# A change to a kernel

A Trainium2 kernel in raw Bass. Each change is traced through the code before it is run; then its result is given, and at the end why.

## The inputs

From the reference program:

~~~python
kernel_name = 'mk_flamingo_gated_d1_seqx_r4_bc7f53'
~~~

The reference program's inputs, by name, type and shape:

~~~text
x: float32 [64, 128, 256]
ctx_1024: float32 [64, 128, 256]
g_xattn: float32 [1]
g_ffn: float32 [1]
L0_xattn_Wq: float32 [256, 256]
L0_xattn_bq: float32 [256]
L0_xattn_Wk: float32 [256, 256]
L0_xattn_bk: float32 [256]
L0_xattn_Wv: float32 [256, 256]
L0_xattn_bv: float32 [256]
L0_xattn_Wo: float32 [256, 256]
L0_xattn_bo: float32 [256]
L0_ffn_w_g: float32 [8, 256]
L0_ffn_c_fc: float32 [8, 256, 1024]
L0_ffn_c_proj: float32 [8, 1024, 256]
~~~

## The kernel

This version passes the check below. Parts that the changes do not touch are left out, as marked.

~~~python
from contextlib import ExitStack
import concourse.bass as bass
from concourse import mybir
F32 = mybir.dt.float32
F32R = mybir.dt.float32r
F16 = mybir.dt.float16
BF16 = mybir.dt.bfloat16
I32 = mybir.dt.int32
ALU = mybir.AluOpType
ACT = mybir.ActivationFunctionType
AX = mybir.AxisListType.X
P = 128
B, S, D = 64, 128, 256
N = B * S
HD, W = 16, 16
DC = D // P
GB = 4
GT = GB * S
NGROUP = B // GB
# ... lines 20 to 26 left out
E, TOPK, F = 8, 2, 1024
# ... lines 28 to 41 left out
WS = 64.0
WA = 16.0
NEG = -1.0e30
C_ID, C_BAND, C_VM, C_TRI, C_ONE = 0, 128, 128 + 512, 128 + 512 + 4, 128 + 512 + 4 + 128
# ... lines 46 to 48 left out
C_E8 = C_TOK + TOPK * B
# ... lines 50 to 54 left out
C_COLR = C_COL + TOPK * B
C_END = C_COLR + TOPK * B
def cnt(k, r, per=1):
    return k * (8 * per) + (r + 1) * per
def gcnt(k, r, per=1):
    return k * (2 * per) + (r // 4 + 1) * per
def build_kernel(nc, x, ctxT, gx, gf, wqT, bq, wkT, bk, wvT, bv, bvP, woP, bo, wgT, w1, w2, consts, out):
    ctx = ExitStack()
    with ctx:
        def sb(name, shape, dt=F32):
            return ctx.enter_context(nc.sbuf_tensor(name, shape, dt))
        def sem(name):
            return ctx.enter_context(nc.semaphore(name))
        xn_rows = nc.dram_tensor("xn_rows", [N + TRASH, DX], F32, kind="Internal").ap()
        w_split = nc.dram_tensor("w_split", [E, P, 2, CE], F16, kind="Internal").ap()
        cst = sb("cst", [P, C_END])
        ident = cst[:, C_ID:C_ID + P]
# ... lines 72 to 76 left out
        logits = sb("logits", [P, B, E])
        att = ctx.enter_context(ExitStack())
        def sa(name, shape, dt=F32):
            return att.enter_context(nc.sbuf_tensor(name, shape, dt))
# ... lines 81 to 86 left out
        ps_m = pa("ps_m", [P, 512])
        w_raw = sa("w_raw", [P, 3, DC, D])
        w_hl = sa("w_hl", [P, 3, 2, DC, D], F16)
        wo_sb = sa("wo_sb", [P, 2, D])
        wg_sb = sa("wg_sb", [P, DC, E])
# ... lines 92 to 97 left out
        gx_s = sa("gx_s", [P, 1])
        xg = sa("xg", [P, 2, GB, D])
        cg = sa("cg", [P, 2, DC, GT])
        c_hl = sa("c_hl", [P, 2, DC, GT], F16)
        xn = sa("xn", [P, GB, D])
        xT_hl = sa("xT_hl", [P, 2, DC, GT], F16)
        stat = sa("stat", [P, GB, 6])
        mv = sa("mv", [P, GB, 2])
        rstd = sa("rstd", [P, GB])
        full = sa("full", [P, DC, GT])
        xb = sa("xb", [P, 2, GB, D])
        q_hl = sa("q_hl", [P, 2, DC, GT], F16)
        qd = sa("qd", [P, 2, 2, DC, GT // QB, V4, QB], F16)
        kT = sa("kT", [P, 2, 2, DC, GB, KS], F16)
        vw = sa("vw", [P, 2, 2, 2, GB, D], F16)
        mx = sa("mx", [P, 16])
        es = sa("es", [P, 2, 16, SLOT])
        esum = sa("esum", [P, 16])
        rinv = sa("rinv", [P, 2, 4, 2])
        pT = sa("pT", [P, 2, 8, P], F16)
        osb = sa("osb", [P, 16, HD])
        oT = sa("oT", [P, 2, 4, QB])
        x1 = sa("x1", [P, 2, D])
        stat2 = sa("stat2", [P, 6])
# ... lines 122 to 128 stand in the diff
        eps_t = sa("eps_t", [P, GB])
        zrow = sa("zrow", [P, DX])
        mr, shift = sa("mr", [P, GB]), sa("shift", [P, GB])
        mr2, shift2 = sa("mr2", [P, 1]), sa("shift2", [P, 1])
        wp_raw = sa("wp_raw", [P, WR, PIECE])
        wp_s = sa("wp_s", [P, 2, 2, PIECE], F16)
        const_in, weights_in, bias_in = sem("const_in"), sem("weights_in"), sem("bias_in")
        wo_in = sem("wo_in")
        init_dve, init_pool, init_act = sem("init_dve"), sem("init_pool"), sem("init_act")
        x_in = [sem(f"x_in{i}") for i in range(2)]
        c_in = [sem(f"c_in{i}") for i in range(2)]
        dve_ln = sem("dve_ln")
        xn_done, xT_ps, xT_hi, xT_lo = sem("xn_done"), sem("xT_ps"), sem("xT_hi"), sem("xT_lo")
        c_hi, c_lo, xb_done = sem("c_hi"), sem("c_lo"), sem("xb_done")
        q_ps, q_hi, q_lo, qd_zero, qd_first = sem("q_ps"), sem("q_hi"), sem("q_lo"), sem("qd_zero"), sem("qd_first")
        qd_in = [sem(f"qd_in{i}") for i in range(2)]
        pads, bias_ps, bias_sum = sem("pads"), sem("bias_ps"), sem("bias_sum")
        k_ps, k_hi, k_lo = sem("k_ps"), sem("k_hi"), sem("k_lo")
        v_ps, v_hi, v_lo = sem("v_ps"), sem("v_hi"), sem("v_lo")
        v_shift = [sem(f"v_shift{i}") for i in range(2)]
        s_ps, mx_done, s_sub, e_done = sem("s_ps"), sem("mx_done"), sem("s_sub"), sem("e_done")
        sum_done = sem("sum_done")
# ... lines 151 to 157 stand in the diff
        full_done = sem("full_done")
        var_done, var2_done = sem("var_done"), sem("var2_done")
        rstd_done, rstd2_done = sem("rstd_done"), sem("rstd2_done")
        mr_done, mr2_done = sem("mr_done"), sem("mr2_done")
        shift_done, shift2_done = sem("shift_done"), sem("shift2_done")
        wp_in = [sem(f"wp_in{i}") for i in range(WR)]
        wp_out = [sem(f"wp_out{i}") for i in range(2)]
        wp_step, wp_done, wp_hi = sem("wp_step"), sem("wp_done"), sem("wp_hi")
        x_g = x.rearrange("(g b s) d -> g s b d", b=GB, s=S)
        c_g = ctxT.rearrange("(c p) (g t) -> g p c t", p=P, t=GT)
        def isint(k):
# ... lines 169 to 175 stand in the diff
        def first(g):
            return -1 if g == 1 else 2 if g == 2 else 4 * g - 7
        def at(r, lag):
            return [4 * g for g in range(1, NGROUP) if first(g) + lag == r]
        def fcnt(r, part):
            return 2 * (r // 4) + (0 if part == 0 else 1)
        def before_scores(r, lag):
            return [r + lag] if r % 4 == (-lag) % 4 and 4 <= r + lag < B else []
        w1_flat = w1.rearrange("e p c f -> e p (c f)")
        w2_flat = w2.rearrange("e p c d -> e p (c d)")
        def piece_of(k, r):
            e, m = k + r // NPIECE, r % NPIECE
            half = DC * F // PIECE
            src = w1_flat if m < half else w2_flat
            if isint(e):
                return src[e, :, (m % half) * PIECE:(m % half + 1) * PIECE], w_split[e, :, :, m * PIECE:(m + 1) * PIECE]
            return (src[bass.ds(e, 1), :, (m % half) * PIECE:(m % half + 1) * PIECE].rearrange("a p n -> p (a n)"),
                    w_split[bass.ds(e, 1), :, :, m * PIECE:(m + 1) * PIECE].rearrange("a p h n -> p (a h) n"))
        block = att.enter_context(nc.Block())
        @block.sync
        def _(sp):
            sp.dma_start(xg[:, 0], x_g[0]).then_inc(x_in[0], 16)
            sp.dma_start(cst[:, :], consts).then_inc(const_in, 16)
            for n, w in enumerate((wqT, wkT, wvT)):
# ... lines 200 to 208 left out
            sp.dma_start(wo_sb[:, :, :], woP).then_inc(wo_in, 16)
            sp.dma_start(wg_sb[:, :, :], wgT.rearrange("(c p) e -> p c e", p=P)).then_inc(wo_in, 16)
# ... lines 211 to 231 left out
                        rows = slice(64 * half + 16 * v, 64 * half + 16 * v + 16)
                        sp.dma_start(qd[rows, g, :, :, :, v].rearrange("p a c n s -> p (a c n) s"),
                                     q_hl[rows, :, :, :].rearrange("p a c (n s) -> p (a c n) s", s=QB)).then_inc(qd_in[g], 16)
            def load_x(k, r):
                g, nxt = (r // 4) % 2, r // 4 + 2
                if nxt < NGROUP:
                    sp.wait_ge(xn_done, gcnt(k, r))
                    sp.wait_ge(xb_done, gcnt(k, r))
                    sp.dma_start(xg[:, g], x_g[nxt]).then_inc(x_in[g], 16)
            def load_c(k, r):
                g, nxt = (r // 4) % 2, r // 4 + 2
                if nxt < NGROUP:
                    sp.wait_ge(c_hi, gcnt(k, r))
                    sp.wait_ge(c_lo, gcnt(k, r))
                    sp.dma_start(cg[:, g], c_g[nxt]).then_inc(c_in[g], 16)
            load_c(0, 0)
            sp.wait_ge(qd_zero, 1)
            sp.wait_ge(init_dve, 3)
            shift_v(0, 0)
            load_x(0, 0)
            def step(k, r):
                if valid(k, r, 2):
                    sp.wait_ge(wp_done, cnt(k, r - 2))
                    sp.dma_start(piece_of(k, r - 2)[1], wp_s[:, r % 2]).then_inc(wp_out[r % 2], 16)
# ... lines 256 to 261 stand in the diff
                    sp.wait_ge(x1_done, cnt(k, r - 2))
                    sp.dma_start(out[bass.ds(row, S), :], x1[:, b]).then_inc(x1_out[b], 16)
                    sp.wait_ge(xn2_done, cnt(k, r - 2))
                    sp.dma_start(xn_rows[bass.ds(row, S), 0:D], xn2[:, b]).then_inc(xn2_out[b], 16)
                for base in at(r, 2):
                    heads_of_q(k, base)
                for base in at(r, 4):
                    shift_v(k, base)
                for base in before_scores(r, 3):
                    load_x(k, base)
# ... lines 272 to 277 stand in the diff
                sp.wait_ge(xn2_out[b], 16 * (B // 2))
            for n in range(WR):
                sp.wait_ge(wp_in[n], 16 * ((B + WR - 1 - n) // WR))
            sp.wait_ge(zero_out, 32)
            for g in range(2):
                sp.wait_ge(x_in[g], 16 * (NGROUP // 2))
                sp.wait_ge(c_in[g], 16 * (NGROUP // 2))
                sp.wait_ge(qd_in[g], 128 * (NGROUP // 2 - 1 + g))
        @block.gpsimd
        def _(pool):
            pool.memset(zrow[:, :], 0.0).then_inc(init_pool, 1)
            pool.memset(mhalf[:, :], -0.5)
            pool.memset(eps_t[:, :], EPS)
            pool.memset(es[:, :, :, :], 0.0).then_inc(init_pool, 1)
            pool.wait_ge(init_pool, 2)
            def split_c(k, r):
                g = (r // 4) % 2
                pool.wait_ge(c_hi, gcnt(k, r))
                pool.tensor_tensor(c_hl[:, 1], cg[:, g], c_hl[:, 0], ALU.subtract).then_inc(c_lo, 1)
            def add_xb(k, r):
                g = (r // 4) % 2
                pool.wait_ge(x_in[g], 16 * (k + r // 8 + 1))
                pool.tensor_tensor(xb[:, g], xg[:, g], gbo[:, :].unsqueeze(1).to_broadcast([P, GB, D]), ALU.add).then_inc(xb_done, 1)
            def low_part(k, r, part):
                g = (r // 4) % 2
                pool.wait_ge(full_done, fcnt(r, part))
                if part == 0:
                    pool.tensor_tensor(xT_hl[:, 1], full[:, :, :], xT_hl[:, 0], ALU.subtract).then_inc(xT_lo, 1)
                if part == 3:
                    pool.tensor_tensor(vw[:, g, 1, 1], full[:, :, :].rearrange("p a (b d) -> p (a b) d", d=D), vw[:, g, 1, 0],
                                       ALU.subtract).then_inc(v_lo, 1)
            def rstd_in(k, r):
                pool.wait_ge(dve_ln, gcnt(k, r, 2))
                pool.tensor_tensor(var_e[:, :], mv[:, :, 1], eps_t[:, :], ALU.add).then_inc(var_done, 1)
                pool.wait_ge(var_done, gcnt(k, r))
                if not isint(k) or r >= 4:
                    pool.wait_ge(xn_done, gcnt(k, r - 4))
                pool.tensor_tensor(rstd[:, :], var_e[:, :], mhalf[:, 0:GB], ALU.pow).then_inc(rstd_done, 1)
                pool.wait_ge(rstd_done, gcnt(k, r))
                pool.tensor_tensor(mr[:, :], mv[:, :, 0], rstd[:, :], ALU.mult).then_inc(mr_done, 1)
                pool.wait_ge(mr_done, gcnt(k, r))
                pool.tensor_tensor(shift[:, :], zrow[:, 0:GB], mr[:, :], ALU.subtract).then_inc(shift_done, 1)
            def low_piece(k, r):
                b = r % 2
                pool.wait_ge(wp_hi, cnt(k, r))
                if not isint(k) or r >= 2:
                    pool.wait_ge(wp_out[b], 16 * (4 * k + r // 2))
                pool.tensor_tensor(wp_s[:, b, 1], wp_raw[:, r % WR], wp_s[:, b, 0], ALU.subtract).then_inc(wp_done, 1)
            rstd_in(0, 0)
            split_c(0, 0)
            rstd_in(0, 4)
            pool.wait_ge(init_act, 2)
            pool.tensor_scalar(gx_s[:, :], gtanh[:, 0:1], 1.0 / WA, None, ALU.mult)
            low_part(0, 0, 3)
            pool.wait_ge(bias_sum, 1)
            pool.tensor_scalar(gbo[:, :], gbo[:, :], gtanh[:, 0:1], None, ALU.mult).then_inc(init_pool, 1)
# ... lines 334 to 340 stand in the diff
                    pool.wait_ge(st2_done, cnt(k, r - 2, 2))
                    pool.tensor_tensor(var_e2[:, :], mv2[:, 1:2], eps_t[:, 0:1], ALU.add).then_inc(var2_done, 1)
                    pool.wait_ge(var2_done, cnt(k, r - 2))
                    if valid(k, r, 3):
                        pool.wait_ge(xn2_done, cnt(k, r - 3))
                    pool.tensor_tensor(rstd2[:, :], var_e2[:, :], mhalf[:, 0:1], ALU.pow).then_inc(rstd2_done, 1)
                    pool.wait_ge(rstd2_done, cnt(k, r - 2))
                    pool.tensor_tensor(mr2[:, :], mv2[:, 0:1], rstd2[:, :], ALU.mult).then_inc(mr2_done, 1)
                    pool.wait_ge(mr2_done, cnt(k, r - 2))
                    pool.tensor_tensor(shift2[:, :], zrow[:, 0:1], mr2[:, :], ALU.subtract).then_inc(shift2_done, 1)
                for base in at(r, 3):
                    low_part(k, base, 3)
                for base in at(r, 0):
                    low_part(k, base, 0)
                for base in at(r, 1):
                    split_c(k, base)
                if valid(k, r, 1):
                    low_piece(k, r - 1)
                for base in before_scores(r, 4):
                    if r >= 1:
                        pool.wait_ge(x1_done, cnt(k, r - 1))
                    add_xb(k, base)
            schedule(pool, step)
        @block.scalar
        def _(act):
            def ctx_hi(k, r):
                g = (r // 4) % 2
                act.wait_ge(c_in[g], 16 * (k + r // 8 + 1))
                if not isint(k) or r >= 4:
                    act.wait_ge(v_ps, gcnt(k, r - 4))
                act.activation(c_hl[:, 0], cg[:, g], ACT.Copy).then_inc(c_hi, 1)
            def keep_full(k, r, part):
                if part > 0:
                    act.wait_ge(xT_lo, gcnt(k, r))
                elif not isint(k) or r >= 4:
                    act.wait_ge(v_lo, gcnt(k, r - 4))
                act.activation(full[:, :, :], ps_g[:, :, :], ACT.Copy).then_inc(full_done, 1)
            def prep(k, r, part):
                g = (r // 4) % 2
                if part == 0:
                    act.wait_ge(xT_ps, gcnt(k, r))
                    act.activation(xT_hl[:, 0], ps_g[:, :, :], ACT.Copy).then_inc(xT_hi, 1)
# ... lines 383 to 395 left out
                if part == 2:
                    act.wait_ge(k_ps, gcnt(k, r))
                    src = ps_g if r >= 4 else ps_p
                    act.activation(kT[:, g, 0, :, :, KPAD:KS], src[:, :, :].rearrange("p c (b s) -> p c b s", b=GB), ACT.Copy).then_inc(k_hi, 1)
                if part == 3:
                    act.wait_ge(v_ps, gcnt(k, r))
                    act.activation(vw[:, g, 1, 0], ps_g[:, :, :].rearrange("p a (b d) -> p (a b) d", d=D), ACT.Copy).then_inc(v_hi, 1)
                    keep_full(k, r, 3)
            def norm_out(k, r, batches):
                g = (r // 4) % 2
                act.wait_ge(shift_done, gcnt(k, r))
                if not isint(k) or r >= 4:
                    act.wait_ge(xT_ps, gcnt(k, r - 4))
                for b in batches:
                    i = act.activation(xn[:, b], xg[:, g, b], ACT.Identity, bias=shift[:, b:b + 1], scale=rstd[:, b:b + 1])
                if GB - 1 in batches:
                    i.then_inc(xn_done, 1)
            def weights(k, r):
                act.wait_ge(s_sub, cnt(k, r))
                win = es[:, r % 2, :, SLOT - KW:SLOT]
                act.activation(win, win, ACT.Exp, scale=HD ** -0.5 / (WA * WA)).then_inc(e_done, 1)
            def norm2(k, r):
                b = r % 2
# ... lines 419 to 426 stand in the diff
                act.activation(wp_raw[:, n], wp_raw[:, n], ACT.Copy, scale=WS).then_inc(wp_step, 1)
                if not isint(k) or r >= 2:
                    act.wait_ge(wp_out[b], 16 * (4 * k + r // 2))
                act.wait_ge(wp_step, cnt(k, r))
                act.activation(wp_s[:, b, 0], wp_raw[:, n], ACT.Copy).then_inc(wp_hi, 1)
            norm_out(0, 0, range(GB))
            act.wait_ge(weights_in, 16 * 3)
            act.activation(w_hl[:, :, 0], w_raw[:, :], ACT.Copy, scale=WA).then_inc(init_act, 1)
            ctx_hi(0, 0)
            prep(0, 0, 0)
            act.wait_ge(bias_in, 16 * 7)
            act.activation(bv_rep[:, :, :], bv_p[:, :].unsqueeze(2).to_broadcast([P, 2, P]), ACT.Copy)
            act.activation(gtanh[:, :], gates[:, :], ACT.Tanh).then_inc(init_act, 1)
            prep(0, 0, 1)
            prep(0, 0, 2)
# ... lines 442 to 447 stand in the diff
                if valid(k, r, 0):
                    for h in range(2):
                        act.wait_ge(pT_ps, cnt(k, r, 2) - 1 + h)
                        act.activation(pT[:, 0, 4 * h:4 * h + 4], ps_p[:, h].rearrange("p (b n) -> p b n", n=P), ACT.Copy).then_inc(pT_hi, 1)
                if valid(k, r, 1):
                    act.wait_ge(oT_ps, cnt(k, r - 1))
                    for half in range(2):
# ... lines 455 to 463 stand in the diff
                    for base in at(r, 0):
                        prep(k, base, 0)
                if valid(k, r, -2):
                    weights(k, r + 2)
                for base in at(r, 1):
                    ctx_hi(k, base)
                for part in (3, 2, 1):
                    for base in at(r, part):
                        prep(k, base, part)
                if at(r, 3):
                    for base in at(r, 0):
                        prep(k, base, 0)
                if valid(k, r, 2):
                    norm2(k, r - 2)
                for base in at(r, -1):
                    norm_out(k, base, range(GB))
            schedule(act, step)
        @block.tensor
        def _(pe):
            def prep(k, r, part):
                g = (r // 4) % 2
                if part == 0:
                    pe.wait_ge(xn_done, gcnt(k, r))
# ... lines 487 to 489 left out
                    for c in range(DC):
                        for b in range(GB):
                            i = pe.transpose(ps_g[:, c, b * P:(b + 1) * P], xn[:, b, c * P:(c + 1) * P], ident)
# ... lines 493 to 535 left out
            pe.wait_ge(wo_in, 32)
            pe.wait_ge(init_act, 2)
            for v in range(2):
                i = pe.matmul(ps_m[:, 0:D], bv_rep[:, v], wo_sb[:, v], start=(v == 0), stop=(v == 1))
            i.then_inc(bias_ps, 1)
            def mask_scores(k, r):
                if not isint(k) or r >= 1:
# ... lines 543 to 569 left out
            def turn_p(k, r):
                pe.wait_ge(e_done, cnt(k, r))
                if not isint(k) or r >= 1:
                    pe.wait_ge(o_done, cnt(k, r - 1))
                for n in range(8):
                    i = pe.transpose(ps_p[:, n // 4, (n % 4) * P:(n % 4 + 1) * P],
                                     es[:, r % 2, 2 * n:2 * n + 2].rearrange("p a s -> p (a s)"), ident)
                    if n % 4 == 3:
                        i.then_inc(pT_ps, 1)
            def turn_o(k, r):
                o = osb[:, :, :].rearrange("p (j a c h) d -> p j a (c h d)", j=2, h=2, a=2)
                for qb in range(4):
                    i = pe.transpose(ps_o[0:64, qb * P:(qb + 1) * P], o[:, qb // 2, qb % 2], ident)
                i.then_inc(oT_ps, 1)
            def heads_out(k, r):
                g, b = (r // 4) % 2, r % 4
                if b == 0:
                    pe.wait_ge(v_hi, gcnt(k, r))
                    pe.wait_ge(v_lo, gcnt(k, r))
                pe.wait_ge(pT_hi, cnt(k, r, 2))
                pe.wait_ge(pT_lo, cnt(k, r, 2))
                for par in (1, 0):
                    if par == 0 and b == 0:
                        pe.wait_ge(v_shift[g], 32 * (k + r // 8 + 1))
                    for half in range(2):
                        for c in range(DC):
                            n = half * 4 + par * 2 + c
                            d0 = c * P + half * 64
                            m = par * 4 + c * 2 + half
                            for a, w in ((0, 0), (0, 1), (1, 0)):
                                for j in range(2):
                                    rows = slice(64 * j, 64 * j + 64)
                                    i = pe.matmul(ps_p[:, j, m * 64:(m + 1) * 64], pT[rows, a, n], vw[rows, g, par, w, b, d0:d0 + 64],
                                                  start=(a == 0 and w == 0), stop=(a == 1))
# ... lines 604 to 630 stand in the diff
                    pe.wait_ge(o_done, cnt(k, r - 1))
                    if valid(k, r, 2):
                        pe.wait_ge(oT_done, cnt(k, r - 2))
                if valid(k, r, 0):
# ... lines 635 to 647 stand in the diff
                for base, part in parts[:1]:
                    prep(k, base, part)
                if valid(k, r, 0):
# ... lines 651 to 658 stand in the diff
                    mask_scores(k, r + 3)
            pe.wait_ge(init_dve, 3)
            mask_scores(0, 0)
            scores(0, 0)
            mask_scores(0, 1)
            scores(0, 1)
            prep(0, 4, 0)
            mask_scores(0, 2)
            schedule(pe, step)
        @block.vector
        def _(dve):
            def norm_in(k, r, batches):
                g = (r // 4) % 2
                dve.wait_ge(x_in[g], 16 * (k + r // 8 + 1))
                for b in batches:
                    i = dve.bn_stats(stat[:, b], xg[:, g, b])
                if GB - 1 in batches:
                    i.then_inc(dve_ln, 1)
            def aggregate_in(k, r):
                for b in range(GB):
                    i = dve.bn_aggr(mv[:, b], stat[:, b])
                i.then_inc(dve_ln, 1)
            def low_q(k, r):
                dve.wait_ge(q_hi, gcnt(k, r))
                for c in range(DC):
                    i = dve.scalar_tensor_tensor(out=q_hl[:, 1, c], in0=ps_g[:, c], scalar=bq_s[:, c:c + 1], in1=q_hl[:, 0, c],
                                                 op0=ALU.add, op1=ALU.subtract)
                i.then_inc(q_lo, 1)
            def low_x(k, r):
                dve.wait_ge(xT_hi, gcnt(k, r))
                dve.tensor_tensor(xT_hl[:, 1], ps_g[:, :, :], xT_hl[:, 0], ALU.subtract).then_inc(xT_lo, 1)
            def masks_of_q(g):
                dve.wait_ge(q_lo, 1)
                for v in range(V4):
                    i = dve.tensor_scalar(qd[:, g, :, :, :, v].rearrange("p a c n s -> p (a c n) s"), q_hl[:, :, :, :].rearrange("p a c (n s) -> p (a c n) s", s=QB),
                                          vmask[:, v:v + 1], None, ALU.mult)
# ... lines 695 to 700 left out
            dve.tensor_copy(identb[:, :], ident)
            dve.tensor_copy(bandb[:, :], cst[:, C_BAND:C_BAND + 512]).then_inc(init_dve, 1)
            dve.wait_ge(init_act, 1)
            dve.scalar_tensor_tensor(out=w_hl[:, :, 1], in0=w_raw[:, :], scalar=WA, in1=w_hl[:, :, 0], op0=ALU.mult, op1=ALU.subtract).then_inc(init_dve, 1)
            low_x(0, 0)
            dve.wait_ge(bias_in, 16 * 7)
            dve.tensor_scalar(bq_s[:, :], bqk[:, 0], WA, None, ALU.mult).then_inc(pads, 1)
            dve.tensor_scalar(bk_n[:, :], bqk[:, 1], -WA, None, ALU.mult)
            dve.tensor_scalar(bv_n[:, :], bv_n[:, :], -WA, None, ALU.mult).then_inc(pads, 1)
# ... lines 710 to 722 left out
            for g in range(2):
                for c in range(DC):
                    dve.tensor_tensor(k_pad(g, c, 1), bk_b[c], k_pad(g, c, 0), ALU.subtract)
                i = dve.tensor_tensor(v_pad(g, 1), bv_b, v_pad(g, 0), ALU.subtract)
            i.then_inc(init_dve, 1)
            def low_k(k, r):
# ... lines 729 to 731 left out
                dve.tensor_tensor(kT[:, g, 1, :, :, KPAD:KS], src[:, :, :].rearrange("p c (b s) -> p c b s", b=GB),
                                  kT[:, g, 0, :, :, KPAD:KS], ALU.subtract).then_inc(k_lo, 1)
# ... lines 734 to 741 left out
            def add_bias():
                dve.wait_ge(bias_ps, 1)
                dve.tensor_tensor(gbo[:, :], ps_m[:, 0:D], gbo[:, :], ALU.add).then_inc(bias_sum, 1)
            def soft(k, r):
# ... lines 746 to 749 left out
                if r >= 2 or not isint(k):
# ... lines 751 to 753 left out
                dve.tensor_tensor(es[:, r % 2, :, SLOT - KW:SLOT], sc, mx[:, :].unsqueeze(2).to_broadcast([P, 16, KW]),
                                  ALU.subtract).then_inc(s_sub, 1)
            def low_p(k, r):
                for h in range(2):
                    dve.wait_ge(pT_hi, cnt(k, r, 2) - 1 + h)
                    dve.tensor_tensor(pT[:, 1, 4 * h:4 * h + 4], ps_p[:, h].rearrange("p (b n) -> p b n", n=P), pT[:, 0, 4 * h:4 * h + 4],
                                      ALU.subtract).then_inc(pT_lo, 1)
            def sum_weights(k, r):
                dve.wait_ge(e_done, cnt(k, r))
                dve.tensor_reduce(esum[:, :], es[:, r % 2, :, SLOT - KW:SLOT], AX, ALU.add).then_inc(sum_done, 1)
            def invert_sums(k, r):
                dve.wait_ge(sum_done, cnt(k, r))
                if not isint(k) or r >= 1:
                    dve.wait_ge(o_done, cnt(k, r - 1))
                dve.reciprocal(rinv[:, :, :, :].rearrange("p j x h -> p h x j"), esum[:, :].rearrange("p (h x j) -> p h x j", h=2, j=2)).then_inc(rinv_done, 1)
            def take_o(k, r):
                dve.wait_ge(rinv_done, cnt(k, r))
                dve.wait_ge(o_ps, cnt(k, r))
                if not isint(k) or r >= 1:
                    dve.wait_ge(oT_ps, cnt(k, r - 1))
                o = ps_p[:, :, :].rearrange("p a (n d) -> p (a n) d", d=64)
                for v in range(V4):
                    rows = slice(32 * v, 32 * v + 32)
                    i = dve.tensor_tensor(osb[rows], o[rows, :, v * HD:(v + 1) * HD],
                                          rinv[rows].rearrange("p j x h -> p (j x h)").unsqueeze(2).to_broadcast([32, 16, HD]), ALU.mult)
                i.then_inc(o_done, 1)
            def residual(k, r):
                b, g = r % 2, (r // 4) % 2
# ... lines 782 to 789 stand in the diff
                    dve.wait_ge(xn2_done, cnt(k, r - 2))
                dve.scalar_tensor_tensor(out=x1[:, b], in0=ps_m[:, 0:D], scalar=gx_s[:, 0:1], in1=xb[:, g, r % 4],
                                         op0=ALU.mult, op1=ALU.add).then_inc(x1_done, 1)
            def stats2(k, r):
                b = r % 2
                dve.wait_ge(x1_done, cnt(k, r))
                dve.bn_stats(stat2[:, :], x1[:, b]).then_inc(st2_done, 1)
            def aggregate2(k, r):
# ... lines 798 to 804 stand in the diff
                    if valid(k, r, 3):
                        dve.wait_ge(shift2_done, cnt(k, r - 3))
                if valid(k, r, 0):
                    sum_weights(k, r)
                if valid(k, r, 2):
                    aggregate2(k, r - 2)
                if valid(k, r, 0):
                    low_p(k, r)
                    invert_sums(k, r)
                if valid(k, r, -2):
                    soft(k, r + 2)
                if valid(k, r, 0):
# ... lines 817 to 824 stand in the diff
                    norm_in(k, base, (0, 1))
                for base in at(r, -2):
                    if base > 8:
                        norm_in(k, base, (2, 3))
                for base in at(r, 1):
                    low_q(k, base)
                for base in at(r, 2):
                    low_k(k, base)
                for base in at(r, -2):
                    if base == 8:
                        norm_in(k, base, range(GB))
                    dve.wait_ge(dve_ln, gcnt(k, base, 2) - 1)
                    dve.wait_ge(shift_done, gcnt(k, base - 4))
# ... lines 838 to 843 stand in the diff
        att.close()
        route_and_experts(nc, ctx, cst, gtanh, logits, xn_rows, w_split, out)
def route_and_experts(nc, ctx, cst, gtanh, logits, xn_rows, w_split, out):
    def sb(name, shape, dt=F32):
        return ctx.enter_context(nc.sbuf_tensor(name, shape, dt))
    def sem(name):
        return ctx.enter_context(nc.semaphore(name))
    ident = cst[:, C_ID:C_ID + P]
    KT = TOPK * B
    idx_all = sb("idx_all", [P, ST + SPARE], I32)
    pick = sb("pick", [P, ST + SPARE, TOPK])
    etab = sb("etab", [P, NT], I32)
    w_sb = sb("we_sb", [P, E, 2, CE], F16)
    w_in = sem("w_in")
    def load_expert(sp, e):
        sp.dma_start(w_sb[:, e], w_split[e]).then_inc(w_in, 16)
    with ExitStack() as rt:
        def sr(name, shape, dt=F32):
            return rt.enter_context(nc.sbuf_tensor(name, shape, dt))
        oh = sr("oh", [P, TOPK, B, E], BF16)
        trib, oneb = sr("trib", [P, P], BF16), sr("oneb", [P, P], BF16)
        lg2 = sr("lg2", [P, B, E])
        tmp = sr("tmp", [P, B, E])
        top = sr("top", [P, TOPK, B])
        eid = sr("eid", [P, TOPK, B])
        io8 = sr("io8", [P, E])
        dlt, ex, den, inv = sr("dlt", [P, B]), sr("ex", [P, B]), sr("den", [P, B]), sr("inv", [P, B])
        prob = sr("prob", [P, B, DX - D])
# ... lines 872 to 877 left out
        ntile, before, base, last = sr("ntile", [P, E]), sr("before", [P, E, E]), sr("base", [P, E]), sr("last", [P, E])
# ... lines 879 to 885 left out
        i128, ist = sr("i128", [P, P], F16), sr("ist", [P, ST], F16)
        late, spot = sr("late", [P, ST]), sr("spot", [P, ST])
        NB = 8
        at_row = sr("at_row", [P, NB, P], F16)
        at_col = sr("at_col", [P, NB, 2, ST], F16)
# ... lines 891 to 901 left out
        def bc(ap):
            return ap.unsqueeze(2).to_broadcast([P, B, E])
# ... lines 904 to 917 left out
        def _(act):
            act.activation(trib[:, :], cst[:, C_TRI:C_TRI + P], ACT.Copy)
            act.activation(oneb[:, :], cst[:, C_ONE:C_ONE + P], ACT.Copy).then_inc(wide_done, 1)
            act.activation(i128[:, :], cst[:, C_I128:C_I128 + P], ACT.Copy)
            act.activation(ist[:, :], cst[:, C_I160:C_I160 + ST], ACT.Copy).then_inc(wide_done, 1)
            act.wait_ge(dlt_done, 1)
            act.activation(ex[:, :], dlt[:, :], ACT.Exp).then_inc(exp_done, 1)
            def token_col(t, j):
                act.activation(at_col[:, j, 1], at_col[:, j, 0], ACT.Copy, scale=toks[:, bass.ds(t, 1)]).then_inc(tok_done, 1)
# ... lines 927 to 934 left out
        def _(dve):
# ... lines 936 to 940 left out
            iota = cst[:, C_E8:C_E8 + E].unsqueeze(1).to_broadcast([P, B, E])
            then(dve.tensor_scalar(io8[:, :], cst[:, C_E8:C_E8 + E], float(E), None, ALU.add))
            src = logits[:, :, :]
            for k in range(TOPK):
                then(dve.tensor_reduce(top[:, k], src, AX, ALU.max))
                then(dve.tensor_tensor(tmp[:, :, :], src, bc(top[:, k]), ALU.is_equal))
                then(dve.scalar_tensor_tensor(out=tmp[:, :, :], in0=tmp[:, :, :], scalar=-float(E),
                                              in1=io8[:, :].unsqueeze(1).to_broadcast([P, B, E]), op0=ALU.mult, op1=ALU.add))
# ... lines 949 to 951 left out
                if k == 0:
                    then(dve.scalar_tensor_tensor(out=lg2[:, :, :], in0=oh[:, 0], scalar=-3.0e38, in1=src, op0=ALU.mult, op1=ALU.add))
                    src = lg2[:, :, :]
            dve.tensor_tensor(dlt[:, :], top[:, 1], top[:, 0], ALU.subtract).then_inc(dlt_done, 1)
# ... lines 956 to 962 left out
            then(dve.tensor_tensor(before[:, :, :], ntile[:, :].unsqueeze(1).to_broadcast([P, E, E]),
                                   cst[:, C_LT8:C_LT8 + E * E].rearrange("p (a b) -> p a b", b=E), ALU.mult))
# ... lines 965 to 971 left out
            dve.tensor_scalar(prob[:, :, 0], inv[:, :], gtanh[:, 1:2], 1.0 / WS, ALU.mult, ALU.mult).then_inc(prob_done, 1)
            dve.wait_ge(prob_done, 1)
            dve.tensor_tensor(prob[:, :, 1], prob[:, :, 0], ex[:, :], ALU.mult).then_inc(prob_done, 1)
            dve.wait_ge(sums_ps, 1)
            then(dve.tensor_tensor(own[:, :, :].rearrange("p t e -> p (t e)"), ps_pre[:, :, :].rearrange("p a b -> p (a b)"),
                                   oh[:, :, :, :].rearrange("p k t e -> p (k t e)"), ALU.mult))
            then(dve.tensor_reduce(rank[:, :], own[:, :, :], AX, ALU.add))
            dve.tensor_scalar(valid_t[:, :], rank[:, :], float(CAP), None, ALU.is_lt)
            then(dve.tensor_tensor(own_base[:, :, :], oh_t, base[:, :].unsqueeze(1).to_broadcast([P, KT, E]), ALU.mult))
            then(dve.tensor_reduce(tbase[:, :], own_base[:, :, :], AX, ALU.add))
            then(dve.scalar_tensor_tensor(out=slot_f[:, :], in0=tbase[:, :], scalar=float(MT), in1=rank[:, :], op0=ALU.mult, op1=ALU.add))
# ... lines 983 to 989 left out
            then(dve.scalar_tensor_tensor(out=hi_f[:, :], in0=hi_f[:, :], scalar=1.0, in1=valid_t[:, :], op0=ALU.add, op1=ALU.mult))
            dve.tensor_tensor(tokv[:, :], cst[:, C_TOK:C_TOK + KT], tr_f[:, :], ALU.subtract)
            then(dve.tensor_scalar(hi_f[:, :], hi_f[:, :], -1.0, None, ALU.add))
            then(dve.tensor_tensor(toks[:, :], tokv[:, :], col_r[:, :], ALU.mult))
            dve.wait_ge(wide_done, 2)
            def hot(t, j):
                dve.tensor_scalar(at_row[:, j], i128[:, :], lo_f[:, bass.ds(t, 1)], None, ALU.is_equal)
                dve.tensor_scalar(at_col[:, j, 0], ist[:, :], hi_f[:, bass.ds(t, 1)], col_v[:, bass.ds(t, 1)], ALU.is_equal, ALU.mult).then_inc(hot_done, 1)
# ... lines 998 to 1010 left out
            dve.tensor_scalar(late[:, :], ps_tab[:, 0:ST], -float(B), None, ALU.is_lt)
            then(dve.scalar_tensor_tensor(out=spot[:, :], in0=ps_tab[:, 0:ST], scalar=float(S), in1=cst[:, C_PB:C_PB + ST], op0=ALU.mult, op1=ALU.add))
            dve.tensor_copy(pick[:, 0:ST, 0], late[:, :])
            then(dve.scalar_tensor_tensor(out=spot[:, :], in0=late[:, :], scalar=float(N), in1=spot[:, :], op0=ALU.mult, op1=ALU.add))
            dve.tensor_scalar(pick[:, 0:ST, 1], late[:, :], -1.0, 1.0, ALU.mult, ALU.add)
            dve.tensor_tensor(idx_all[:, 0:ST], spot[:, :], ps_tab[:, ST:2 * ST], ALU.add)
        @block.tensor
        def _(pe):
# ... lines 1019 to 1027 left out
            for k in range(TOPK):
                for e in range(E):
                    i = pe.matmul(ps_pre[:, k].rearrange("p (t e) -> p t e", e=E)[:, :, e], tot_rows[:, e],
                                  trib[:, k * B:(k + 1) * B], start=False, stop=(e == E - 1))
# ... lines 1032 to 1051 left out
    x_hl = sb("xe_hl", [P, 2, SUB, 2, D], F16)
    xT = sb("xe_T", [P, 2, 2, DC, MT], F16)
    r_sb = sb("r_sb", [P, 2, 2 * MT])
    sq_sb = sb("sq_sb", [P, 2, 2 * MT])
    h_hl = sb("h_hl", [P, HR, 2, 2 * MT], F16)
# ... lines 1057 to 1088 left out
    def _(pool):
        def gather(t, b, q):
# ... lines 1091 to 1096 left out
            for s in range(SUB):
                pool.indirect_dma_start(rows_in[:, b, s], None, xn_rows,
                                        bass.IndirectOffsetOnAxis(ap=idx_st[:, q, s:s + 1], axis=0)).then_inc(g_in[b], 16)
        def scatter(t, b, q):
            if given(t, 1):
                pool.wait_ge(y_out, 16 * SUB * t)
            for s in range(SUB):
                pool.wait_ge(ye_sb, SUB * t + s + 1)
                pool.sem_inc(pool_turn, 1)
                pool.indirect_dma_start(out, bass.IndirectOffsetOnAxis(ap=idx_st[:, q, s:s + 1], axis=0),
# ... lines 1107 to 1120 left out
    def _(act):
        def x_hi(t, b):
# ... lines 1123 to 1125 left out
            act.activation(x_hl[:, b, :, 0], rows_in[:, b, :, 0:D], ACT.Copy).then_inc(xe_hi, 1)
        def evac(t, b, q):
# ... lines 1128 to 1130 left out
            for s in range(SUB):
# ... lines 1132 to 1135 left out
                act.activation(y_sb[:, b, s], ps_y[:, b, s, 0:D], ACT.Copy, scale=p_st[:, q, s:s + 1]).then_inc(ye_sb, 1)
        def step(t, b, q):
            for c in range(NCH):
# ... lines 1139 to 1144 left out
                act.activation(r_sb[:, c % 2], ps_h[:, c % 2], ACT.Relu, scale=1.0 / WS).then_inc(relu_done, 1)
# ... lines 1146 to 1155 left out
    def _(pe):
        def weights(v, hl, at, n):
            return w_sb[:, bass.ds(v, 1), hl, at:at + n].rearrange("p a n -> p (a n)")
# ... lines 1159 to 1186 left out
        def expert_of(t):
            return pe.value_load(etab[0:1, t:t + 1] if isinstance(t, int) else etab[0:1, bass.ds(t, 1)], min_val=0, max_val=E - 1)
# ... lines 1189 to 1203 left out
    def _(dve):
        def stage(t, q):
            dve.tensor_copy(idx_st[:, q], idx_all[:, bass.ds(t * SUB, SUB)]).then_inc(staged, 1)
        def scale_rows(t, b, q):
            dve.tensor_tensor(p_two[:, :, :], rows_in[:, b, :, D:D + 2], pick[:, bass.ds(t * SUB, SUB)], ALU.mult).then_inc(p_mul, 1)
            dve.wait_ge(p_mul, t + 1)
            dve.tensor_reduce(p_st[:, q], p_two[:, :, :], AX, ALU.add).then_inc(p_done, 1)
        def x_lo(t, b):
# ... lines 1212 to 1214 left out
            dve.tensor_tensor(x_hl[:, b, :, 1], rows_in[:, b, :, 0:D], x_hl[:, b, :, 0], ALU.subtract).then_inc(xe_lo, 1)
        def step(t, b, q):
            for c in range(NCH):
                n = NCH * t + c
                dve.wait_ge(relu_done, n + 1)
                dve.tensor_tensor(sq_sb[:, c % 2], r_sb[:, c % 2], r_sb[:, c % 2], ALU.mult).then_inc(sq_done, 1)
                dve.wait_ge(sq_done, n + 1)
                dve.wait_ge(h_hi, n + 1)
                dve.tensor_tensor(h_hl[:, c % HR, 1], sq_sb[:, c % 2], h_hl[:, c % HR, 0], ALU.subtract).then_inc(h_lo, 1)
# ... lines 1224 to 1236 left out
def pack_constants():
# ... lines 1238 to 1255 left out
    c[:, C_TOK:C_TOK + TOPK * B] = p[:, None]
# ... lines 1257 to 1261 left out
    c[:, C_COL:C_COL + TOPK * B] = np.arange(TOPK * B)[None] - TOPK * B
    c[:, C_COLR:C_COLR + TOPK * B] = 1.0 / c[:, C_COL:C_COL + TOPK * B]
    return c
def kernel(x, ctx_1024, g_xattn, g_ffn, L0_xattn_Wq, L0_xattn_bq, L0_xattn_Wk, L0_xattn_bk, L0_xattn_Wv, L0_xattn_bv,
# ... lines 1266 to 1298 left out
    return r.results[0]["out_rows"][:N].reshape(B, S, D)
~~~

## The check

Each version is built for the chip and then run in the instruction-level simulator with its race detector on. The run must end, and the outputs must be finite and agree with the reference within bounds. A version can fail by a data race, a semaphore race, a deadlock, NaN or inf, wrong values, a read of memory that it has not written, or a refusal by the build. The simulator fills memory that was never written with NaN and refuses most reads of bytes that still belong to an earlier tile.

## Change 1, to the kernel above

~~~diff
--- before.py
+++ after.py
@@ -122,7 +122,9 @@
         mv2 = sa("mv2", [P, 2])
         rstd2 = sa("rstd2", [P, 1])
         xn2 = sa("xn2", [P, 2, D])
-        x2T = sa("x2T", [P, DC, P])
+        x2_hl = sa("x2_hl", [P, 2, 2, D], F16)
+        x2T = sa("x2T", [P, 2, 2 * DC, P], F16)
+        wg_hl = sa("wg_hl", [P, 2, DC, E], F16)
         var_e = sa("var_e", [P, GB])
         var_e2 = sa("var_e2", [P, 1])
         mhalf = sa("mhalf", [P, GB])
@@ -151,7 +153,8 @@
         pT_ps, pT_hi, pT_lo, rinv_done = sem("pT_ps"), sem("pT_hi"), sem("pT_lo"), sem("rinv_done")
         o_ps, o_done, oT_ps, oT_done = sem("o_ps"), sem("o_done"), sem("oT_ps"), sem("oT_done")
         y_ps, x1_done, st2_done, xn2_done = sem("y_ps"), sem("x1_done"), sem("st2_done"), sem("xn2_done")
-        x2T_ps, x2T_done, lg_ps, lg_done = sem("x2T_ps"), sem("x2T_done"), sem("lg_ps"), sem("lg_done")
+        x2_hi, x2_lo, x2T_in, lg_ps, lg_done = sem("x2_hi"), sem("x2_lo"), sem("x2T_in"), sem("lg_ps"), sem("lg_done")
+        wg_hi, wg_lo = sem("wg_hi"), sem("wg_lo")
         x1_out = [sem(f"x1_out{i}") for i in range(2)]
         xn2_out = [sem(f"xn2_out{i}") for i in range(2)]
         zero_out = sem("zero_out")
@@ -169,7 +172,7 @@
             return isinstance(k, int)
         def valid(k, r, lag):
             return not isint(k) or (8 * k + r - lag >= 0 and 8 * k + r - lag < B)
-        LAGS = 3
+        LAGS = 4
         def schedule(eng, step):
             for r in range(B + LAGS):
                 step(0, r)
@@ -256,6 +259,13 @@
                     if valid(k, r, -1):
                         n = (r + 1) % WR
                         sp.dma_start(wp_raw[:, n], piece_of(k, r + 1)[0]).then_inc(wp_in[n], 16)
+                if valid(k, r, 3):
+                    b = (r - 3) % 2
+                    sp.wait_ge(x2_hi, cnt(k, r - 3))
+                    sp.wait_ge(x2_lo, cnt(k, r - 3))
+                    if valid(k, r, 5):
+                        sp.wait_ge(lg_ps, cnt(k, r - 5))
+                    sp.dma_start_transpose(x2T[:, b], x2_hl[:, b].rearrange("p h d -> p (h d)")).then_inc(x2T_in, 16)
                 if valid(k, r, 2):
                     b = r % 2
                     row = (8 * k + r - 2) * S
@@ -272,6 +282,7 @@
                 for base in at(r, 2):
                     load_c(k, base)
             schedule(sp, step)
+            sp.wait_ge(x2T_in, 16 * B)
             for b in range(2):
                 sp.wait_ge(wp_out[b], 16 * (B // 2))
                 sp.wait_ge(x1_out[b], 16 * (B // 2))
@@ -334,7 +345,15 @@
             pool.wait_ge(init_pool, 3)
             add_xb(0, 0)
             low_part(0, 4, 0)
+            def low_x2(k, r):
+                b = r % 2
+                pool.wait_ge(x2_hi, cnt(k, r))
+                if r >= 2:
+                    pool.wait_ge(x2T_in, 16 * (r - 1))
+                pool.tensor_tensor(x2_hl[:, b, 1], xn2[:, b], x2_hl[:, b, 0], ALU.subtract).then_inc(x2_lo, 1)
             def step(k, r):
+                if valid(k, r, 3):
+                    low_x2(k, r - 3)
                 for base in at(r, -1):
                     rstd_in(k, base)
                 if valid(k, r, 2):
@@ -419,8 +438,12 @@
                 act.wait_ge(shift2_done, cnt(k, r))
                 if not isint(k) or r >= 2:
                     act.wait_ge(xn2_out[b], 16 * (4 * k + r // 2))
-                    act.wait_ge(x2T_ps, cnt(k, r - 2))
+                    act.wait_ge(x2_lo, cnt(k, r - 2))
                 act.activation(xn2[:, b], x1[:, b], ACT.Identity, bias=shift2[:, 0:1], scale=rstd2[:, 0:1]).then_inc(xn2_done, 1)
+                act.wait_ge(xn2_done, cnt(k, r))
+                if r >= 2:
+                    act.wait_ge(x2T_in, 16 * (r - 1))
+                act.activation(x2_hl[:, b, 0], xn2[:, b], ACT.Copy).then_inc(x2_hi, 1)
             def high_piece(k, r):
                 b, n = r % 2, r % WR
                 act.wait_ge(wp_in[n], 16 * (r // WR + 1))
@@ -442,6 +465,8 @@
             prep(0, 0, 3)
             norm_out(0, 4, range(GB))
             weights(0, 0)
+            act.wait_ge(wo_in, 32)
+            act.activation(wg_hl[:, 0], wg_sb[:, :, :], ACT.Copy, scale=WS).then_inc(wg_hi, 1)
             prep(0, 4, 0)
             weights(0, 1)
             def step(k, r):
@@ -455,9 +480,6 @@
                         i = act.activation(oT[64 * half:64 * half + 64], ps_o[0:64, :].rearrange("p (q v s) -> p v q s", q=4, v=V4)[:, 2 * half:2 * half + 2],
                                            ACT.Copy)
                     i.then_inc(oT_done, 1)
-                if valid(k, r, 3):
-                    act.wait_ge(x2T_ps, cnt(k, r - 3))
-                    act.activation(x2T[:, :, :], ps_m[:, D:2 * D].rearrange("p (c n) -> p c n", c=DC), ACT.Copy).then_inc(x2T_done, 1)
                 if valid(k, r, 1):
                     high_piece(k, r - 1)
                 if not at(r, 3):
@@ -604,27 +626,23 @@
                 i.then_inc(o_ps, 1)
             def project_o(k, r):
                 pe.wait_ge(oT_done, cnt(k, r))
-                if not isint(k) or r >= 2:
-                    pe.wait_ge(x2T_done, cnt(k, r - 2))
                 if not isint(k) or r >= 1:
                     pe.wait_ge(x1_done, cnt(k, r - 1))
                 else:
                     pe.wait_ge(bias_sum, 1)
-                if not isint(k) or r >= 3:
-                    pe.wait_ge(lg_done, cnt(k, r - 3))
                 for v in range(2):
                     i = pe.matmul(ps_m[:, 0:D], oT[:, v].rearrange("p q s -> p (q s)"), wo_sb[:, v], start=(v == 0), stop=(v == 1))
                 i.then_inc(y_ps, 1)
-            def turn_x2(k, r):
+            def route(k, r):
+                pe.wait_ge(x2T_in, 16 * (r + 1))
+                if r >= 1:
+                    pe.wait_ge(lg_done, cnt(k, r - 1))
+                else:
+                    pe.wait_ge(wg_lo, 1)
                 for c in range(DC):
-                    i = pe.transpose(ps_m[:, D + c * P:D + (c + 1) * P], xn2[:, r % 2, c * P:(c + 1) * P], ident)
-                i.then_inc(x2T_ps, 1)
-            def route(k, r):
-                pe.wait_ge(x2T_done, cnt(k, r))
-                if not isint(k) or r >= 1:
-                    pe.wait_ge(lg_done, cnt(k, r - 1))
-                for c in range(DC):
-                    i = pe.matmul(ps_m[:, D:D + E], x2T[:, c], wg_sb[:, c], start=(c == 0), stop=(c == DC - 1))
+                    for a, w in ((0, 0), (0, 1), (1, 0)):
+                        i = pe.matmul(ps_m[:, D:D + E], x2T[:, r % 2, a * DC + c], wg_hl[:, w, c], start=(c == 0 and a == 0 and w == 0),
+                                      stop=(c == DC - 1 and a == 1))
                 i.then_inc(lg_ps, 1)
             def step(k, r):
                 if valid(k, r, 1):
@@ -635,13 +653,6 @@
                     turn_p(k, r)
                 if valid(k, r, 1):
                     turn_o(k, r - 1)
-                if valid(k, r, 3):
-                    pe.wait_ge(xn2_done, cnt(k, r - 3))
-                    if valid(k, r, 2):
-                        pe.wait_ge(x1_done, cnt(k, r - 2))
-                    if not isint(k) or r >= 4:
-                        pe.wait_ge(lg_done, cnt(k, r - 4))
-                    turn_x2(k, r - 3)
                 if valid(k, r, -2):
                     scores(k, r + 2)
                 parts = [(base, part) for part in (3, 2, 1, 0) for base in at(r, part)]
@@ -651,8 +662,8 @@
                     heads_out(k, r)
                 if valid(k, r, 1):
                     project_o(k, r - 1)
-                if valid(k, r, 3):
-                    route(k, r - 3)
+                if valid(k, r, 4):
+                    route(k, r - 4)
                 for base, part in parts[1:]:
                     prep(k, base, part)
                 if valid(k, r, -3):
@@ -782,8 +793,6 @@
                 if isint(k) and k == 0 and r == 0:
                     dve.wait_ge(init_pool, 3)
                 dve.wait_ge(y_ps, cnt(k, r))
-                if not isint(k) or r >= 2:
-                    dve.wait_ge(lg_ps, cnt(k, r - 2))
                 dve.wait_ge(xb_done, gcnt(k, r))
                 if not isint(k) or r >= 2:
                     dve.wait_ge(x1_out[b], 16 * (4 * k + r // 2))
@@ -798,7 +807,7 @@
                 dve.bn_aggr(mv2[:, :], stat2[:, :]).then_inc(st2_done, 1)
             def keep_logits(k, r):
                 dve.wait_ge(lg_ps, cnt(k, r))
-                dve.tensor_copy(logits[:, bass.ds(8 * k + r, 1)].rearrange("p a e -> p (a e)"), ps_m[:, D:D + E]).then_inc(lg_done, 1)
+                dve.tensor_scalar(logits[:, r], ps_m[:, D:D + E], 1.0 / WS, None, ALU.mult).then_inc(lg_done, 1)
             def step(k, r):
                 if valid(k, r, 2):
                     dve.wait_ge(st2_done, cnt(k, r - 2, 2) - 1)
@@ -817,8 +826,8 @@
                     take_o(k, r)
                 if valid(k, r, 1):
                     residual(k, r - 1)
-                if valid(k, r, 3):
-                    keep_logits(k, r - 3)
+                if valid(k, r, 4):
+                    keep_logits(k, r - 4)
                 if valid(k, r, 1):
                     stats2(k, r - 1)
                 for base in at(r, -3):
@@ -838,6 +847,8 @@
                     aggregate_in(k, base)
             soft(0, 0)
             add_bias()
+            dve.wait_ge(wg_hi, 1)
+            dve.scalar_tensor_tensor(out=wg_hl[:, 1], in0=wg_sb[:, :, :], scalar=WS, in1=wg_hl[:, 0], op0=ALU.mult, op1=ALU.subtract).then_inc(wg_lo, 1)
             soft(0, 1)
             schedule(dve, step)
             dve.wait_ge(lg_done, B)
~~~

### Trace

1. Hunks in the diff's order.
   - Tiles: `x2T` goes from [P,DC,P] F32 to [P,2,2*DC,P] F16; `x2_hl` and `wg_hl` are new.
   - Semaphores: `x2T_ps`, `x2T_done` leave; `x2_hi`, `x2_lo`, `x2T_in`, `wg_hi`, `wg_lo` enter. `x2T_in` is one semaphore.
   - `LAGS` 3 to 4.
   - SP: a DMA transpose of `x2_hl[:, b]` into `x2T[:, b]`, +16 on `x2T_in`; a tail wait of 16*B.
   - Pool: `low_x2(r-3)` at the head of each step.
   - ACT: `norm2` also writes `x2_hl[:, b, 0]`; `wg_hl[:, 0]` is built; the PSUM evacuation of x2T goes.
   - PE: `turn_x2` goes; `project_o` loses its `x2T_done` and `lg_done` waits; `route` moves to lag 4 with six matmuls into `ps_m[:, D:D+E]`.
   - DVE: `residual` loses `lg_ps`; `keep_logits` moves to lag 4 and scales by 1/WS; `wg_hl[:, 1]` is built.

2. Space. Per partition, `x2_hl` is 2*2*256*2 = 2048 bytes. `x2T` is 2*4*128*2 = 2048 against 1024 before. `wg_hl` is 2*2*8*2 = 64. Growth is 3136 bytes; the total cannot be formed because tiles are left out.

3. Operands of the transpose. The source is [128, 512] F16 in SBUF; the destination is [128, 4, 128] F16 in SBUF, issued from SP. The Trainium skill's DMA page asks for HWDGE, a 2-byte dtype, a partition count that is a multiple of 16 and an SBUF destination; all hold. Block j = h*2+c puts column h*256+c*128+p on partition p, and `route` reads index `a*DC + c`, which agrees. All transposes come from SP, so there is one stream.

4. Values. `wg_hl` carries WS = 64 and the x2 halves carry scale 1. The three products (0,0), (0,1), (1,0) sum to 64 times the logit, and `keep_logits` multiplies by 1/64. Start is at c=0, a=0, w=0 and stop at c=1, a=1. The logits row `logits[:, r]` is [P, E]. Nothing is wrong here.

5. First writes. `wg_hl[:, 0]` is written by ACT after `wo_in` 32, before `wg_hi`; DVE waits `wg_hi` 1 and increments `wg_lo`; `route(0)` waits `wg_lo` 1. `wg_hl[:, 0]` is thus covered too. `x2_hl[:, b, 0]` is written after `xn2_done` of the same row, and both halves are awaited by SP through `x2_hi` and `x2_lo`.

6. Could the new waits close a cycle? For row n: `norm2(n)` is in ACT step n+2, `low_x2(n)` in Pool step n+3, the transpose in SP step n+3, and `route(n)` in PE step n+4. `norm2(n)` needs `x2_lo` of n-2 (Pool step n+1) and `x2T_in` 16*(n-1) (SP step n+1). The transpose of row n needs `lg_ps` of n-2 (PE step n+2). Every arrow points to an earlier step, or within step n+3 to Pool's head. Last trip: row 63, transpose at r=66, `route` at r=67, and the loop runs to B+3 = 67. It drains.

7. Slot reuse. `x2T[:, b]` of row n was last read by `route(n-2)`, covered by `lg_ps`. `x2_hl[:, b]` of row n was last read by transpose n-2. Both ACT and Pool ask `x2T_in >= 16*(n-1)`, nominally transposes 0..n-2. The count is right if increments arrive in DMA order.

8. Do they? How many transposes can be in flight? Transpose 1 (SP step 4) waits `x2_hi` 2, `x2_lo` 2, and no `lg_ps`, since `valid(0,4,5)` is false. For row 1, `r >= 2` is false in `norm2` and `low_x2`, so nothing behind its issue waits for transpose 0. SP between them waits on `x1_done`, `xn2_done`, `wp_done` and, in `shift_v`, `v_hi` and `v_lo`, none of them `x2T_in`. Both transposes may therefore be outstanding.

9. The waits that meet this: `norm2(2)` and `low_x2(2)` wait `x2T_in >= 16`, and so does `route(0)`. With transposes 0 and 1 in flight, part of each one's 16 can make 16. Middle trip, n=30: transpose 30 needs only `x2T_in >= 464`, that is 0..28 done, so 29 and 30 overlap while `route(29)` waits for 480. The skill's DMA page states that completion is not FIFO per issuing engine, and that two DMAs in flight on one semaphore let a wait pass before the earlier has landed. Other printed recurring streams, `x1_out`, `xn2_out`, `x_in` and `wp_in`, have a semaphore per slot; `x2T_in` does not. The suspicion stands: different increments can meet the same wait.

10. The removed waits on `ps_m`, [P,512] F32, exactly one bank. At step 4 PE runs `project_o(3)`, increments `y_ps`, then `route(0)` writes columns 256..263. DVE's `residual(3)` reads columns 0..255 after `y_ps` 4. Before the change it waited `lg_ps` of row 1, which was that same step's `route`. Now `route(0)` waits `x2T_in` and `wg_lo`, neither of which is `residual(3)`. The skill's PSUM page counts a TensorE write beside a VectorE read in one bank and quadrant as a collision even at disjoint columns. This too is open, at every step from 4 on.

11. The other direction: `project_o(r-1)` against `keep_logits(r-5)`. In the steady loop `heads_out(r)` waits `pT_lo` of row r, which DVE produces after that logits copy, so it closes. At r=64 there is no `heads_out`; `x1_done` of row 62 precedes `keep_logits(59)`, leaving a gap in the tail.

12. Weighing. Two faults remain: the shared `x2T_in` and the bank overlap in `ps_m`. The semaphore ambiguity exists once transpose 1 is issued early in step 4, before the late `project_o(3)`/`route(0)` pair of that step, and it touches three waiting engines. The bank overlap comes slightly later. The forecast is a semaphore race on `x2T_in`, with the PSUM conflict as the close alternative.

Verdict before the run: it fails with a semaphore race (chance of passing: 7 in 100).

### Result

The version failed with a data race.

~~~text
PsumBankConflict: PSUM bank conflict (core 0): DVE READ(ps_m) and the earlier PE WRITE(ps_m) both use PSUM bank 7, partitions 0-31, and nothing orders them: the earlier instruction is PE instruction #806 and engine DVE is only synchronized with PE instructions through #800.
Prior Instruction I-4958 :  PE Matmult out=[dt.float32@ps_m_set+256:[[512, 128], [1, 8]]] in=[dt.float16@wg_hl_set+8:[[32, 128], [1, 8]], dt.float16@x2T_set+384:[[1024, 128], [1, 128]]] start_tensor_calc=False stop_tensor_calc=True tile_size=(128, 128) tile_position=(0, 0)  update:S[lg_ps]++1
Current Instruction I-13729 : DVE TensorScalarPtr wait:S[xn2_done]>=2 out=[dt.float32@x1_set+256:[[512, 128], [1, 256]]] in=[dt.float32@ps_m_set:[[512, 128], [1, 256]], dt.float32@gx_s_set:[[1, 128], [1, 1]], dt.float32@xb_set+768:[[2048, 128], [1, 256]]] op0=AluOpType.mult reverse0=False op1=AluOpType.add reverse1=False apply_transpose=False is_tensor_scalar_addr=False is_scalar_tensor_tensor=True is_tensor_tensor_scan=False negate_second_output=False  update:S[x1_done]++1
~~~

## Trying a fix

Step 10 found this: PE #806 is `route(0)`'s sixth matmul; DVE's `TensorScalarPtr` is `residual(3)`, synchronized only through #800. Removing `residual`'s `lg_ps` wait exposed it; lag 4 requires row r-3. Step 11's tail gap needs `lg_done`; steps 8-9 need `x2T_in` per slot.

~~~diff
--- before.py
+++ after.py
@@ -154,5 +154,6 @@
         o_ps, o_done, oT_ps, oT_done = sem("o_ps"), sem("o_done"), sem("oT_ps"), sem("oT_done")
         y_ps, x1_done, st2_done, xn2_done = sem("y_ps"), sem("x1_done"), sem("st2_done"), sem("xn2_done")
-        x2_hi, x2_lo, x2T_in, lg_ps, lg_done = sem("x2_hi"), sem("x2_lo"), sem("x2T_in"), sem("lg_ps"), sem("lg_done")
+        x2_hi, x2_lo, lg_ps, lg_done = sem("x2_hi"), sem("x2_lo"), sem("lg_ps"), sem("lg_done")
+        x2T_in = [sem(f"x2T_in{i}") for i in range(2)]
         wg_hi, wg_lo = sem("wg_hi"), sem("wg_lo")
         x1_out = [sem(f"x1_out{i}") for i in range(2)]
@@ -266,5 +267,5 @@
                     if valid(k, r, 5):
                         sp.wait_ge(lg_ps, cnt(k, r - 5))
-                    sp.dma_start_transpose(x2T[:, b], x2_hl[:, b].rearrange("p h d -> p (h d)")).then_inc(x2T_in, 16)
+                    sp.dma_start_transpose(x2T[:, b], x2_hl[:, b].rearrange("p h d -> p (h d)")).then_inc(x2T_in[b], 16)
                 if valid(k, r, 2):
                     b = r % 2
@@ -283,5 +284,6 @@
                     load_c(k, base)
             schedule(sp, step)
-            sp.wait_ge(x2T_in, 16 * B)
+            for b in range(2):
+                sp.wait_ge(x2T_in[b], 16 * (B // 2))
             for b in range(2):
                 sp.wait_ge(wp_out[b], 16 * (B // 2))
@@ -350,5 +352,5 @@
                 pool.wait_ge(x2_hi, cnt(k, r))
                 if r >= 2:
-                    pool.wait_ge(x2T_in, 16 * (r - 1))
+                    pool.wait_ge(x2T_in[b], 16 * (r // 2))
                 pool.tensor_tensor(x2_hl[:, b, 1], xn2[:, b], x2_hl[:, b, 0], ALU.subtract).then_inc(x2_lo, 1)
             def step(k, r):
@@ -443,5 +445,5 @@
                 act.wait_ge(xn2_done, cnt(k, r))
                 if r >= 2:
-                    act.wait_ge(x2T_in, 16 * (r - 1))
+                    act.wait_ge(x2T_in[b], 16 * (r // 2))
                 act.activation(x2_hl[:, b, 0], xn2[:, b], ACT.Copy).then_inc(x2_hi, 1)
             def high_piece(k, r):
@@ -627,4 +629,6 @@
             def project_o(k, r):
                 pe.wait_ge(oT_done, cnt(k, r))
+                if not isint(k) or r >= 4:
+                    pe.wait_ge(lg_done, cnt(k, r - 4))
                 if not isint(k) or r >= 1:
                     pe.wait_ge(x1_done, cnt(k, r - 1))
@@ -635,5 +639,5 @@
                 i.then_inc(y_ps, 1)
             def route(k, r):
-                pe.wait_ge(x2T_in, 16 * (r + 1))
+                pe.wait_ge(x2T_in[r % 2], 16 * (r // 2 + 1))
                 if r >= 1:
                     pe.wait_ge(lg_done, cnt(k, r - 1))
@@ -794,4 +798,6 @@
                     dve.wait_ge(init_pool, 3)
                 dve.wait_ge(y_ps, cnt(k, r))
+                if not isint(k) or r >= 3:
+                    dve.wait_ge(lg_ps, cnt(k, r - 3))
                 dve.wait_ge(xb_done, gcnt(k, r))
                 if not isint(k) or r >= 2:
~~~

`residual(r)` now follows `route(r-3)`, and `project_o(r)` follows `keep_logits(r-4)`, so neither pair meets in the bank. Each `x2T_in` slot counts one parity: 16 times r//2 before reuse, r//2+1 before `route`, 16*(B//2) at the end. A later transpose of the slot waits for the earlier `route`. The waits point to earlier work, so no cycle is expected. One more semaphore and left-out lines are the remaining risks. Chance of passing: 86 in 100.

The patched version passed the check.

The run confirms a pass with all hunks together, not on a chip; it proves neither the `lg_done` wait nor the `x2T_in` split alone. The patch cures the reported fault. It gives up the overlap of `residual(r)` with `route(r-3)`. The `lg_done` wait adds no new condition to a PE step that also runs `route`, which asks the same count; it only comes before `project_o`.

## Why change 1 failed

The deciding rule is on the Trainium skill's PSUM page: two engines collide per bank and quadrant, even at disjoint columns. Before the change, `residual(r)` waited for `lg_ps` of row r-2, which was the route of the same PE step at lag 3. On a chip, colliding reads mostly return wrong data and an error status, so `x1` could come out wrong whenever the two accesses overlap.

The trace in hindsight. Step 10 found the reported pair. Step 12 went wrong: it ranked `x2T_in` first because transpose 1 can be issued early, and called the bank overlap "slightly later". Each fault is a missing order, and neither needs an overlap in the run. The increments of transpose 1 are ordered neither after the waits for 16 nor after the increments of transpose 0. For the bank pair, `i.then_inc(y_ps, 1)` is followed by `route(k, r - 4)`, and no printed wait ordered that with `residual`. An early issue alone did not show that the semaphore race would be the one reported first.

Step 10's "every step from 4 on" is too wide, as `residual` ends with row 63 in step 64.

The semaphore fault of step 9 is supported by the code and the DMA page, but no run reported it: the first stopped at the bank conflict. The patched version lacks it. There the next transpose of a slot waits for `lg_ps` of the route that waited on that slot, so an uncounted increment comes after the wait. The tail gap of step 11 was not reported either; the patched version makes `project_o(63)` wait for `lg_done` of row 59.

To carry over. When a stage that shares a PSUM bank moves to another lag or waits on it are deleted, pair each access by another engine with every matmul into that bank and quadrant that no remaining wait orders with it, whatever the columns. Judge a shared DMA semaphore by order as well: an increment that a wait did not count must come after that wait or after the increments it counted.
